# A change to a kernel

A Trainium2 kernel in Tile. Each change is traced through the code before it is run; then its result is given, and at the end why.

## The inputs

From the reference program:

~~~python
kernel_name = 'mk_adj_preln_d2_adj_512_650f68'
~~~

The reference program's inputs, by name, type and shape:

~~~text
x: float32 [2708, 512]
adj: float32 [2708, 2708]
L0_gnn_W: float32 [8, 512, 64]
L0_gnn_b: float32 [8, 64]
L0_gnn_a_self: float32 [8, 64]
L0_gnn_a_neigh: float32 [8, 64]
L1_gnn_W1: float32 [512, 64]
L1_gnn_W2: float32 [64, 64]
L1_gnn_W3: float32 [512, 64]
L1_gnn_U1: float32 [2, 512, 512]
L1_gnn_U2: float32 [2, 512, 512]
L1_gnn_U3: float32 [2, 512, 512]
L1_gnn_gamma: float32 [512]
L1_gnn_beta: float32 [512]
~~~

## The kernel

This version passes the check below. Parts that the changes do not touch are left out, as marked.

~~~python
import math
from contextlib import ExitStack
import concourse.bass as bass
import concourse.tile as tile
from concourse import mybir
from concourse.masks import make_identity
from concourse._compat import with_exitstack
# ... lines 8 to 13 stand in the diff
AX = mybir.AxisListType
PSUM = bass.MemoryType.PSUM
DRAM = bass.MemoryType.DRAM
PE = mybir.EngineType.PE
ACT = mybir.EngineType.Activation
DVE = mybir.EngineType.DVE
SP = mybir.EngineType.SP
P = 128
LEAKY_ALPHA = 0.2
LN_EPS = 1e-5
P_NUC = 0.9
X_LO = math.exp(-4.0)
# ... lines 26 to 35 stand in the diff
    tc: tile.TileContext,
    x: bass.AP,
    adj: bass.AP,
    adj_t: bass.AP,
    w_gat: bass.AP,
    b_gat: bass.AP,
    a_self: bass.AP,
    a_neigh: bass.AP,
    w1: bass.AP,
    w2: bass.AP,
# ... lines 46 to 52 left out
):
    nc = tc.nc
    N, D = x.shape
    H, _, DH = w_gat.shape
    DA = w1.shape[1]
    STEPS = u1.shape[0]
    assert D == H * DH == 512 and STEPS == 2 and DA == 64
    KD = D // P
    NT = -(-N // P)
    rows = [min(P, N - i * P) for i in range(NT)]
    cols = [slice(i * P, i * P + rows[i]) for i in range(NT)]
    NFULL = N // P
    NCH = -(-N // 512)
    CW = -(-(-(-N // NCH)) // 4) * 4
    chunks = [(c, min(c + CW, N)) for c in range(0, N, CW)]
    TG = 4
    tgroups = [list(range(g, min(g + TG, NT))) for g in range(0, NT, TG)]
    G = 2
    pairs = [list(range(g, min(g + G, NT))) for g in range(0, NT, G)]
    quads = [list(range(g, min(g + 2 * G, NT))) for g in range(0, NT, 2 * G)]
    dram = ctx.enter_context(tc.tile_pool(name="dram", bufs=1, space=DRAM))
    const = ctx.enter_context(tc.tile_pool(name="const", bufs=1))
    x1_d = dram.tile([N, D], F32, name="x1_d")
    y_d = dram.tile([N, D], F32, name="y_d")
    kq_d = dram.tile([P, N], F32, name="kq_d")
# ... lines 78 to 81 left out
    xfb_d = dram.tile([2, N, D], F32, name="xfb_d")
    xa_d = dram.tile([N, D], F32, name="xa_d")
    en_d = dram.tile([H, N], F32, name="en_d")
    ident = const.tile([P, P], F32, name="ident")
    make_identity(nc, ident)
    ident_b = const.tile([P, P], BF16, name="ident_b")
    nc.vector.tensor_copy(ident_b, ident)
    q_t = [const.tile([P, P], F32, name=f"q_t{i}") for i in range(2 * G)]
    for q in q_t:
        nc.gpsimd.memset(q, 0.0)
    nhalf = const.tile([P, 1], F32, name="nhalf")
    nc.vector.memset(nhalf, -0.5)
    rsum = const.tile([P, NT], F32, name="rsum")
    csum = const.tile([P, NT], F32, name="csum")
    rinv = const.tile([P, NT], F32, name="rinv")
    cinv = const.tile([P, NT], F32, name="cinv")
# ... lines 98 to 104 stand in the diff
        nc.vector.bn_stats(st[:pr], src)
# ... lines 106 to 112 stand in the diff
            nc.tensor.transpose(pt[:, k, :pr], src[:pr, k * P:(k + 1) * P], ident[:pr, :pr])
        dst = pool.tile([P, KD, P], F32, name=name)
        nc.scalar.copy(dst[:, :, :pr], pt[:, :, :pr])
        return dst
    C = 1.0 - LEAKY_ALPHA
    DV = DH + 1
    HG = 4
    hgroups = [list(range(g, min(g + HG, H))) for g in range(0, H, HG)]
    nchunks = [(c, min(c + 512, N)) for c in range(0, N, 512)]
    with ExitStack() as l0:
        big = l0.enter_context(tc.tile_pool(name="l0", bufs=1))
# ... lines 124 to 131 left out
        with tc.tile_pool(name="l0w", bufs=1) as wp, tc.tile_pool(name="l0p", bufs=2) as pp, \
                tc.tile_pool(name="l0ps", bufs=2, space=PSUM) as ps:
# ... lines 134 to 140 left out
            for i, vec in enumerate((a_self, a_neigh)):
                v_b = pp.tile([P, D], F32, name="v_b")
                nc.sync.dma_start(out=v_b, in_=row_bcast(vec, D))
                for k in range(KD):
                    prod = pp.tile([P, D], F32, name="prod")
                    nc.vector.tensor_mul(prod, w_sb[:, k, :], v_b)
                    nc.vector.tensor_reduce(wa[:, k, i * H:(i + 1) * H],
                                            prod.rearrange("p (h d) -> p h d", h=H),
                                            axis=AX.X, op=OP.add)
            hs = wp.tile([P, KD, NT], F32, name="hs")
            r_t = wp.tile([H, N], F32, name="r_t")
            for t in range(NT):
                pr = rows[t]
                xt = pp.tile([P, D], F32, name="xt", bufs=3)
                nc.sync.dma_start(out=xt[:pr], in_=x[cols[t], :])
                h = pp.tile([P, D], F32, name="h")
                layernorm(pp, xt[:pr], h[:pr], pr)
# ... lines 158 to 162 left out
                for k in range(KD):
                    nc.scalar.activation(h_t[:, k, :pr], pt[:, k, :pr], AF.Copy,
                                         accum_out=hs[:, k, t:t + 1])
# ... lines 166 to 177 left out
                nc.scalar.activation(fw[:pr, t, :, DH], pe[:pr], AF.Exp)
                nc.scalar.activation(kk[:pr, t, :], pe[:pr], AF.Exp, scale=-C)
                nc.scalar.activation(r_t[:, cols[t]], pr_t[:, :pr], AF.Exp, scale=C)
                nc.vector.tensor_mul(fw[:pr, t, :, :DH],
                                     pf[:pr].rearrange("p (h d) -> p h d", h=H),
                                     fw[:pr, t, :, DH:].to_broadcast([pr, H, DH]))
            nc.sync.dma_start(out=en_d, in_=r_t)
            hsum = wp.tile([P, KD], F32, name="hsum")
            nc.vector.tensor_reduce(hsum, hs, axis=AX.X, op=OP.add)
            psum_f = ps.tile([P, D], F32, name="pf")
            for k in range(KD):
                hsum_b = pp.tile([P, P], F32, name="hsum_b")
                nc.vector.tensor_copy(hsum_b, hsum[:, k:k + 1].to_broadcast([P, P]))
# ... lines 191 to 193 left out
        adjp = l0.enter_context(tc.tile_pool(name="l0adj", bufs=2))
        rbp = l0.enter_context(tc.tile_pool(name="l0r", bufs=2))
        tp = l0.enter_context(tc.tile_pool(name="l0t", bufs=10))
        work = l0.enter_context(tc.tile_pool(name="l0work", bufs=2))
        small = l0.enter_context(tc.tile_pool(name="l0small", bufs=3))
        ps_o = l0.enter_context(tc.tile_pool(name="l0pso", bufs=6, space=PSUM))
        ps_t = l0.enter_context(tc.tile_pool(name="l0pst", bufs=1, space=PSUM))
# ... lines 201 to 207 left out
        for ci, (n0, n1) in enumerate(nchunks):
            cw = n1 - n0
            tiles = [t for t in range(NT) if n0 <= t * P < n1]
# ... lines 211 to 215 left out
            for t in range(NT):
                pr = rows[t]
                a_c.append(adjp.tile([P, 512], F32, name="a_c", bufs=NT + 2))
                nc.sync.dma_start(out=a_c[t][:pr, :cw], in_=adj_t[cols[t], n0:n1])
                s_c = small.tile([P, 512], BF16, name="s_c", bufs=4)
                wide = min(512, NT * P - n0)
                if pr < P or cw < wide:
                    nc.gpsimd.memset(s_c, 0.0)
                nc.scalar.activation(s_c[:pr, :cw], a_c[t][:pr, :cw], AF.Copy,
                                     accum_out=cpart[:pr, t, ci:ci + 1])
# ... lines 226 to 228 left out
                nc.sync.dma_start(out=s_d[t * P:(t + 1) * P, n0:n0 + wide], in_=s_c[:, :wide])
            for t in tiles:
                row_sums(t)
            o_t = work.tile([DV, H, 512], F32, name="o_t", bufs=1)
            for grp in hgroups:
                po = [ps_o.tile([DV, 512], F32, name="po") for _ in grp]
                for t in range(NT):
                    pr = rows[t]
                    for i, hd in enumerate(grp):
                        e = tp.tile([P, 512], F32, name="e")
                        nc.vector.scalar_tensor_tensor(e[:pr, :cw], r_b[:pr, hd, :cw], kk[:pr, t, hd:hd + 1],
                                                       a_c[t][:pr, :cw], op0=OP.max, op1=OP.mult)
                        nc.tensor.matmul(po[i][:, :cw], lhsT=fw[:pr, t, hd, :], rhs=e[:pr, :cw],
                                         start=(t == 0), stop=(t == NT - 1))
                for i, hd in enumerate(grp):
                    nc.scalar.copy(o_t[:, hd, :cw], po[i][:, :cw])
            for t in tiles:
                pr = rows[t]
# ... lines 247 to 251 left out
                den = small.tile([P, H], F32, name="den")
                pos = []
                for g, grp in enumerate(hgroups):
                    pn = ps_t.tile([P, HG, DV], F32, name=f"pn{g}")
                    for i, hd in enumerate(grp):
                        nc.tensor.transpose(pn[:pr, i, :], o_t[:, hd, c0:c0 + pr], ident[:DV, :DV])
                    nc.vector.tensor_scalar(den[:pr, grp[0]:grp[-1] + 1], pn[:pr, :, DH],
                                            lone_n[:pr, t:t + 1], None, op0=OP.add)
                    pos.append(pn)
                rden = small.tile([P, H], F32, name="rden")
                nc.vector.reciprocal(rden[:pr], den[:pr])
                for pn, grp in zip(pos, hgroups):
                    s = slice(grp[0], grp[-1] + 1)
                    nc.vector.scalar_tensor_tensor(
                        o3[:pr, s, :], fsum.rearrange("p (h d) -> p h d", h=H)[:pr, s, :],
                        lone[:pr, t:t + 1], pn[:pr, :, :DH], op0=OP.mult, op1=OP.add)
                nc.gpsimd.tensor_mul(o3[:pr], o3[:pr], rden[:pr].unsqueeze(2).to_broadcast([pr, H, DH]))
                nc.gpsimd.tensor_add(o[:pr], o[:pr], b_b[:pr])
                nc.vector.scalar_tensor_tensor(o[:pr], o[:pr], 0.0, xt[:pr], op0=OP.max, op1=OP.add)
                nc.gpsimd.dma_start(out=x1_d[cols[t], :], in_=o[:pr])
        if NFULL:
            nc.vector.tensor_reduce(csum[:, :NFULL], cpart[:, :NFULL, :], axis=AX.X, op=OP.add)
        if NFULL < NT:
            nc.vector.tensor_reduce(csum[:rows[-1], NFULL:], cpart[:rows[-1], NFULL:, :], axis=AX.X, op=OP.add)
    for r, c0, c1 in [(P, 0, NFULL), (rows[-1], NFULL, NT)]:
        if c0 == c1:
            continue
        s = (slice(0, r), slice(c0, c1))
        for v, inv in ((rsum, rinv), (csum, cinv)):
            nc.vector.tensor_scalar(v[s], v[s], 1.0, 1e-12, op0=OP.add, op1=OP.max)
            nc.vector.reciprocal(inv[s], v[s])
        nc.vector.tensor_mul(ratio[s], cinv[s], rsum[s])
    kw = const.tile([P, KD, 2 * DA], F32, name="kw")
    with tc.tile_pool(name="w12", bufs=1) as wp, tc.tile_pool(name="w12ps", bufs=1, space=PSUM) as ps:
        nc.sync.dma_start(out=kw[:, :, :DA], in_=w3.rearrange("(k p) a -> p k a", p=P))
# ... lines 287 to 297 left out
            nc.tensor.matmul(pw[:, k], lhsT=w1_t[:, k], rhs=w2_sb, start=True, stop=True)
        nc.scalar.copy(kw[:, :, DA:], pw)
    def project(psum, v_t, t, dst):
        pr = rows[t]
        pk = psum.tile([P, KD, P], F32, name="t")
        for k in range(KD):
            nc.tensor.matmul(pk[:, 0, :pr], lhsT=kw[:, k, :], rhs=v_t[:, k, :pr],
                             start=(k == 0), stop=(k == KD - 1))
        nc.scalar.copy(dst, pk[:, 0, :pr])
# ... lines 307 to 325 stand in the diff
                nc.scalar.copy(q_t[t % (2 * G)][:DA, :rows[t]], self.kq_s[DA:2 * DA, cols[t]])
        def products(self):
            wide, small, ps_l = self.pools
            for t in self.grp:
                pr = rows[t]
                p = wide.tile([P, N], F32, name="p", bufs=4)
                for c0, c1 in chunks:
                    pl = ps_l.tile([P, 512], F32, name="t")
                    nc.tensor.matmul(pl[:pr, :c1 - c0], lhsT=q_t[t % (2 * G)][:, :pr], rhs=self.kq_s[:, c0:c1],
# ... lines 335 to 464 stand in the diff
            v.reciprocal(fr, cut)
            v.tensor_mul(over, over, fr)
            for i, pr in tiles:
                v.tensor_scalar(junk_b[:pr], ps_[i][:pr], cut[:pr, i:i + 1], None, op0=OP.is_equal)
                v.tensor_tensor_scan(ps_[i][:pr], junk_b[:pr], junk_b[:pr], 0.0, OP.add, OP.bypass)
                v.scalar_tensor_tensor(fr[:pr, i:i + 1], ps_[i][:pr, N - 1:N], 1.0, over[:pr, i:i + 1],
                                       op0=OP.add, op1=OP.subtract)
                v.scalar_tensor_tensor(junk_b[:pr], ps_[i][:pr], fr[:pr, i:i + 1], junk_b[:pr],
                                       op0=OP.is_ge, op1=OP.mult)
                v.scalar_tensor_tensor(keep[i][:pr], junk_b[:pr], 0.0, keep[i][:pr],
                                       op0=OP.is_equal, op1=OP.mult, accum_out=den[:pr, i:i + 1])
        def bisect():
            v.memset(ends[:, 0, 0], X_LO)
            v.memset(ends[:, 1, 0], X_HI)
            for _ in range(BISECT_STEPS):
                v.tensor_add(cur[:, 0], ends[:, 0, 0], ends[:, 1, 0])
                v.tensor_scalar(cur[:, 0], cur[:, 0], 0.5, None, op0=OP.mult)
                v.tensor_mul(th, cur[:, 0], cur[:, 0])
                v.tensor_mul(th, th, th)
                for i, pr in tiles:
                    v.scalar_tensor_tensor(junk_b[:pr], ps_[i][:pr], th[:pr, i:i + 1], ps_[i][:pr],
                                           op0=OP.is_ge, op1=OP.mult, accum_out=cur[:pr, 2, i:i + 1])
                v.tensor_tensor(side[:, 0], cur[:, 2], thr, op=OP.is_ge)
                v.tensor_tensor(side[:, 1], cur[:, 2], thr, op=OP.is_lt)
                v.copy_predicated(ends[:, 0, 0], side[:, 0], cur[:, 0])
                v.copy_predicated(ends[:, 1, 0], side[:, 1], cur[:, 0])
            v.tensor_mul(d, ends[:, :, 0], ends[:, :, 0])
            v.tensor_mul(d, d, d)
            half = junk.shape[1]
            for i, pr in tiles:
                v.scalar_tensor_tensor(keep[i][:pr], ps_[i][:pr], d[:pr, 1, i:i + 1], ps_[i][:pr],
                                       op0=OP.is_ge, op1=OP.mult, accum_out=over[:pr, i:i + 1])
                v.scalar_tensor_tensor(ps_[i][:pr], ps_[i][:pr], d[:pr, 0, i:i + 1], ps_[i][:pr],
                                       op0=OP.is_ge, op1=OP.mult)
                v.tensor_tensor(ps_[i][:pr], ps_[i][:pr], keep[i][:pr], op=OP.subtract)
                for c0 in range(0, N, half):
                    w = min(half, N - c0)
                    within = ps_[i][:pr, c0:c0 + w]
                    v.tensor_tensor_scan(junk[:pr, :w], within, within, over[:pr, i:i + 1], OP.add, OP.bypass)
                    v.tensor_copy(over[:pr, i:i + 1], junk[:pr, w - 1:w])
                    v.tensor_tensor(junk[:pr, :w], junk[:pr, :w], within, op=OP.subtract)
                    v.scalar_tensor_tensor(within, junk[:pr, :w], thr[:pr, i:i + 1], within,
# ... lines 507 to 534 stand in the diff
            what = what[0] | what[1] | what[2] | what[3]
# ... lines 536 to 551 stand in the diff
        big = pool.tile([P, D], F32, name="split_b")
        low = pool.tile([P, D], F32, name="split_l")
        nc.scalar.mul(big[:pr], x, 4097.0)
        eng.tensor_tensor(low[:pr], big[:pr], x, op=OP.subtract)
        eng.tensor_tensor(dst[:pr, 0], big[:pr], low[:pr], op=OP.subtract)
        nc.gpsimd.tensor_tensor(dst[:pr, 1], x, dst[:pr, 0].bitcast(F32), op=OP.subtract)
    def split_rows(pool, eng, x, t, to):
        hl = pool.tile([P, 2, D], F32R, name="split_hl")
        if rows[t] < P:
            nc.gpsimd.memset(hl.bitcast(F32), 0.0)
        split(pool, eng, x, hl, rows[t])
        nc.gpsimd.dma_start(out=to[t * P:(t + 1) * P], in_=hl.bitcast(F32))
    for s in range(STEPS):
        last = s == STEPS - 1
        with ExitStack() as st:
            big = st.enter_context(tc.tile_pool(name=f"s{s}big", bufs=1))
            wide = st.enter_context(tc.tile_pool(name=f"s{s}wide", bufs=2))
            sp = st.enter_context(tc.tile_pool(name=f"s{s}sp", bufs=4 if last else 3))
            work = st.enter_context(tc.tile_pool(name=f"s{s}work", bufs=2))
            up = st.enter_context(tc.tile_pool(name=f"s{s}u", bufs=4))
            parts = None if last else st.enter_context(tc.tile_pool(name=f"s{s}parts", bufs=1))
            small = st.enter_context(tc.tile_pool(name=f"s{s}small", bufs=2))
            ps_t = st.enter_context(tc.tile_pool(name=f"s{s}pst", bufs=2, space=PSUM))
            ps_a = st.enter_context(tc.tile_pool(name=f"s{s}psa", bufs=2, space=PSUM))
            ps_s = st.enter_context(tc.tile_pool(name=f"s{s}pss", bufs=1, space=PSUM))
            va = big.tile([P, NT, D], F32, name="va")
            kq_s = big.tile([P, N], F32, name="kq")
            if not last:
                for t in range(NT):
                    pr = rows[t]
                    x1 = work.tile([P, D], F32, name="xw", bufs=2)
                    nc.sync.dma_start(out=x1[:pr], in_=x1_d[cols[t], :])
                    layernorm(small, x1[:pr], va[:pr, t, :], pr)
# ... lines 585 to 588 left out
            else:
                h = (NT - NT % G - G) * P
                for c in (slice(0, h), slice(h, N)):
                    nc.sync.dma_start(out=kq_s[:, c], in_=kq_d[:, c])
                for t in range(NT):
                    nc.sync.dma_start(out=va[:rows[t], t, :], in_=xa_d[cols[t], :])
# ... lines 595 to 598 left out
            def part(half, b):
# ... lines 600 to 604 left out
                if last or first:
                    half[:] = [ps_s.tile([P, D], F32, name=f"q{i}") for i in range(len(quad))]
                hl_d = (fhl_d if first else bhl_d) if last else vhl_d
                cs = range(NT) if last else range(0, NT // 2) if first else range(NT // 2, NT)
                steps = []
                def product(c):
                    hl = sp.tile([P, 2, D], F32R, name="hl")
                    nc.sync.dma_start(out=hl.bitcast(F32), in_=hl_d[c * P:(c + 1) * P])
                    s_b = sp.tile([P, 2 * G * P], BF16, name="s_b", bufs=3)
                    nc.sync.dma_start(out=s_b[:, :w], in_=s_d[c * P:(c + 1) * P, quad[0] * P:quad[0] * P + w])
                    s_r = sp.tile([P, 2 * G * P], F32R, name="s_r", bufs=3 if last else 2)
                    nc.gpsimd.tensor_copy(s_r[:, :w], s_b[:, :w])
                    for j in range(len(quad)):
                        for h in range(2):
                            nc.tensor.matmul(half[j], lhsT=s_r[:, j * P:(j + 1) * P], rhs=hl[:, h],
                                             start=(c == 0 and h == 0), stop=(c == NT - 1 and h == 1))
                def scaled(t, ps, i, inv, to):
                    pr = rows[t]
                    x = work.tile([P, D], F32, name="xe")
                    nc.scalar.activation(x[:pr], ps[:pr], AF.Copy, scale=inv[:pr, t:t + 1])
                    nc.gpsimd.dma_start(out=xfb_d[i, cols[t], :], in_=x[:pr])
                    if not last:
                        split_rows(parts, nc.gpsimd, x[:pr], t, to)
                steps += [lambda c=c: product(c) for c in cs]
                if last or not first:
                    for j, t in enumerate(quad):
                        if first or not last:
                            steps.append(lambda j=j, t=t: scaled(t, half[j], 0, rinv, fhl_d))
                        if not first:
                            steps.append(lambda j=j, t=t: scaled(t, half[j], 1, cinv, bhl_d))
                return steps
            def diffused(grp):
                out_ = []
                for i in range(2):
                    for t in grp:
                        x = work.tile([P, D], F32, name=f"x{i}")
                        nc.sync.dma_start(out=x[:rows[t]], in_=xfb_d[i, cols[t], :])
                        out_.append(x)
                return out_[:len(grp)], out_[len(grp):]
            def attended(grp, keep, rden, fills, others, then):
                def turned(i, t, cs):
                    pr = rows[t]
                    pt = ps_t.tile([P, TG, P], F32, name="t")
                    at = work.tile([P, TG, P], F32, name="at")
                    for j, c in enumerate(cs):
                        nc.tensor.transpose(pt[:rows[c], j, :pr], keep[i][:pr, cols[c]], ident[:pr, :pr])
                    full = sum(rows[c] == P for c in cs)
                    for r, j0, j1 in ((P, 0, full), (rows[cs[-1]], full, len(cs))):
                        if j0 < j1:
                            nc.scalar.copy(at[:r, j0:j1, :pr], pt[:r, j0:j1, :pr])
                    return at
                steps = [(i, t, cs) for i, t in enumerate(grp) for cs in tgroups]
                at = turned(*steps[0])
                xa = []
                total = len(others)
# ... lines 660 to 667 stand in the diff
                        nc.tensor.matmul(pa[:pr], lhsT=at[:rows[c], j, :pr], rhs=va[:rows[c], c, :],
                                         start=(c == 0), stop=(c == NT - 1))
                    while others and len(others) * len(steps) > total * (len(steps) - 1 - n):
                        others.pop(0)()
                    if cs[-1] == NT - 1:
                        xa.append(work.tile([P, D], F32, name="xa"))
                        nc.scalar.activation(xa[i][:pr], pa[:pr], AF.Copy, scale=rden[:pr, i:i + 1])
                        if not last:
                            nc.gpsimd.dma_start(out=xa_d[cols[t], :], in_=xa[i][:pr])
                    at = nxt
                return xa, at
            def turned_rows(grp, v):
                return [transposed(up, ps_t, v[i], rows[t], "v_t") for i, t in enumerate(grp)]
            def mixed(grp, v_t, xb, xa):
                pz = [ps_a.tile([P, D], F32, name="a") for _ in grp]
                for n, u in enumerate((u1, u2, u3)):
                    nxt = turned_rows(grp, (xb, xa)[n]) if n < 2 else None
                    for k in range(KD):
                        u_k = up.tile([P, D], F32, name="u_k", bufs=4 if last else 3)
                        nc.sync.dma_start(out=u_k, in_=u[s, k * P:(k + 1) * P, :])
                        for i, t in enumerate(grp):
                            nc.tensor.matmul(pz[i][:rows[t]], lhsT=v_t[i][:, k, :rows[t]], rhs=u_k,
                                             start=(n == 0 and k == 0), stop=(n == 2 and k == KD - 1))
                    if n == 2 and not last:
                        for i, t in enumerate(grp):
                            kq = small.tile([P, P], F32, name="kq_t", bufs=1)
                            project(ps_t, v_t[i], t, kq[:, :rows[t]])
                            nc.gpsimd.dma_start(out=kq_d[:, cols[t]], in_=kq[:, :rows[t]])
                    v_t = nxt
                out_ = []
                for i, t in enumerate(grp):
                    pr = rows[t]
                    y = work.tile([P, D], F32, name="yo")
                    nc.scalar.copy(y[:pr], pz[i][:pr])
                    z = work.tile([P, D], F32, name="xw", bufs=2) if last else va[:, t, :]
                    if last:
                        nc.sync.dma_start(out=z[:pr], in_=y_d[cols[t], :])
                    nc.gpsimd.tensor_tensor(y[:pr], y[:pr], z[:pr], op=OP.add)
                    if not last:
                        nc.gpsimd.dma_start(out=y_d[cols[t], :], in_=y[:pr])
# ... lines 708 to 717 stand in the diff
                nc.gpsimd.dma_start(out=out[cols[t], :], in_=y[:pr])
            pools = (wide, small, ps_t)
            NP = len(pairs)
            with tc.manual_schedule(engines={PE, ACT, DVE, SP}):
# ... lines 722 to 728 stand in the diff
                lg[1].queries()
                for step in part(half, 0):
                    step()
                done = []
                ready = None
                for g in range(-1, NP):
                    fills = []
                    if g + 2 < NP:
                        lg[g + 2].products()
# ... lines 738 to 751 stand in the diff
                            xf, xb = diffused(pairs[g])
                            xa, v_t = attended(pairs[g], keep, rden, fills, others, lambda: turned_rows(pairs[g], xf))
                        for step in others:
                            step()
                        if g >= 0:
                            done.extend(mixed(pairs[g], v_t, xb, xa))
# ... lines 758 to 769 stand in the diff
_OUTS = [((2708, 512), 'float32')]
def kernel(**inputs):
    import numpy as _np
    import concourse.bacc as _bacc
    import concourse.tile as _tile
    from concourse import mybir as _mybir
    from concourse.bass_utils import run_bass_kernel_spmd as _run
    nc = _bacc.Bacc("TRN2", target_bir_lowering=False, num_devices=1)
    arrays, args = {}, []
    for name in _INS:
# ... lines 780 to 782 left out
        args.append(nc.dram_tensor(f"in_{name}_dram", a.shape, _mybir.dt.from_np(a.dtype), kind="ExternalInput").ap())
    for i, (shape, dtype) in enumerate(_OUTS):
        dt = _mybir.dt.from_np(_np.dtype(dtype))
        args.append(nc.dram_tensor(f"out_{i}_dram", shape, dt, kind="ExternalOutput").ap())
    with _tile.TileContext(nc) as tc:
        kernel_body(tc, *args)
# ... lines 789 to 791 left out
~~~

## The check

Each version is built for the chip and then run in the instruction-level simulator with its race detector on. The run must end, and the outputs must be finite and agree with the reference within bounds. A version can fail by a data race, a semaphore race, a deadlock, NaN or inf, wrong values, a read of memory that it has not written, or a refusal by the build. The simulator fills memory that was never written with NaN and refuses most reads of bytes that still belong to an earlier tile. Tile gives a tile its slot at its first write; tiles of one tag take their slots in the order in which the code first writes them, while other ready work may be reordered; a deadlock over slots is found when the kernel is built.

## Change 1, to the kernel above

~~~diff
--- before.py
+++ after.py
@@ -8,6 +8,7 @@
 F32 = mybir.dt.float32
 BF16 = mybir.dt.bfloat16
 I32 = mybir.dt.int32
+U8 = mybir.dt.uint8
 F32R = mybir.dt.float32r
 AF = mybir.ActivationFunctionType
 OP = mybir.AluOpType
@@ -26,10 +27,13 @@
 X_HI = 1.003
 BISECT_STEPS = 28
 GUESS = ((0.715, -0.82, 0.4), (0.711, -0.798, 0.392))
+ABOUT = (0.9, 1.0, 1.1)
 CURVE = 0.4
-AIM = 4.0
 CAP = 0.06
-EVALS = (4, 7)
+AIM = (4.0, 8.0)
+ROUNDS = (2, 4)
+MORE_ROUNDS = 3
+NEXT = (8, 16)
 @with_exitstack
 def kernel_body(
     ctx: ExitStack,
@@ -98,7 +102,7 @@
     ratio = const.tile([P, NT], F32, name="ratio")
     def row_bcast(ap, n):
         return bass.AP(tensor=ap.tensor, offset=ap.offset, ap=[[0, P], [1, n]])
-    def layernorm(pool, src, dst, pr):
+    def layernorm(pool, src, dst, pr, later=False):
         st = pool.tile([P, 6], F32, name="ln_st")
         mv = pool.tile([P, 2], F32, name="ln_mv")
         rs = pool.tile([P, 1], F32, name="ln_rs")
@@ -106,7 +110,11 @@
         nc.vector.bn_aggr(mv[:pr], st[:pr])
         nc.gpsimd.tensor_scalar(rs[:pr], mv[:pr, 1:2], LN_EPS, None, op0=OP.add)
         nc.gpsimd.tensor_tensor(rs[:pr], rs[:pr], nhalf[:pr], OP.pow)
-        nc.vector.tensor_scalar(dst, src, mv[:pr, 0:1], rs[:pr], op0=OP.subtract, op1=OP.mult)
+        def scale():
+            nc.vector.tensor_scalar(dst, src, mv[:pr, 0:1], rs[:pr], op0=OP.subtract, op1=OP.mult)
+        if later:
+            return scale
+        scale()
     def transposed(pool, psum, src, pr, name):
         pt = psum.tile([P, KD, P], F32, name="t")
         for k in range(KD):
@@ -307,19 +315,14 @@
     sides = const.tile([P, 2, G], F32, name="sides")
     nc.vector.memset(sides[:, 0], 0.0)
     nc.vector.memset(sides[:, 1], 1.0)
-    guess = const.tile([P, STEPS], F32, name="guess")
+    powers = const.tile([P, STEPS, 2, G], F32, name="powers")
     for s in range(STEPS):
-        nc.vector.memset(guess[:, s:s + 1], GUESS[s][2])
+        for i in range(2):
+            nc.vector.memset(powers[:, s, i], GUESS[s][i])
+    NA = len(ABOUT)
     class Logits:
         def __init__(self, pools, s, grp, kq_s):
             self.pools, self.s, self.grp, self.kq_s = pools, s, grp, kq_s
-            _, small, _ = pools
-            self.tot = small.tile([P, G], F32, name="tot")
-            self.half = small.tile([P, 2, G], F32, name="half")
-            self.x0 = small.tile([P, G], F32, name="x0")
-            if any(rows[t] < P for t in grp) or len(grp) < G:
-                nc.gpsimd.memset(self.tot, 1.0)
-                nc.gpsimd.memset(self.half, 1.0)
             self.p = []
         def queries(self):
             for t in self.grp:
@@ -335,130 +338,168 @@
                                      start=True, stop=True)
                     nc.scalar.copy(p[:pr, c0:c1], pl[:pr, :c1 - c0])
                 self.p.append(p)
-        def exp(self):
+        def exp(self, looks=True):
             _, small, _ = self.pools
+            gp = nc.gpsimd
+            grp = self.grp
+            self.tot = small.tile([P, G], F32, name="tot")
+            self.half = small.tile([P, G], F32, name="half")
+            self.pts = small.tile([P, NA, 3, G], F32, name="pts")
+            self.th = small.tile([P, NA, G], F32, name="th_a")
+            self.thr, self.top, self.cap = (small.tile([P, G], F32, name=n) for n in ("thr", "top", "cap"))
+            self.nth = small.tile([P, NA, G], F32, name="nth", bufs=1)
+            self.above = small.tile([P, NA, G], F32, name="above", bufs=1)
+            self.signs = small.tile([P, NA, G], F32, name="signs", bufs=1)
+            self.ragged = any(rows[t] < P for t in grp) or len(grp) < G
+            if self.ragged:
+                for x in (self.tot, self.half, self.above, self.signs, self.pts):
+                    nc.gpsimd.memset(x, 1.0)
             nmx = small.tile([P, 2, G], F32, name="nmx1")
             for i, t in enumerate(self.grp):
                 pr = rows[t]
                 nc.vector.tensor_reduce(nmx[:pr, 0, i:i + 1], self.p[i][:pr], axis=AX.X, op=OP.max, negate=True)
-            def root(i, pr, p, j):
-                if j == 0:
-                    nc.scalar.mul(nmx[:pr, 1, i:i + 1], nmx[:pr, 0, i:i + 1], 0.5)
-                w = slice(0, N // 2) if j == 0 else slice(N // 2, N)
-                junk = small.tile([P, N // 2], BF16, name="junk_h", bufs=1)
-                nc.scalar.activation(junk[:pr, :w.stop - w.start], p[:pr, w], AF.Exp, scale=0.5,
-                                     bias=nmx[:pr, 1, i:i + 1], accum_out=self.half[:pr, j, i:i + 1])
-            def full(i, pr, p):
-                nc.scalar.activation(p[:pr], p[:pr], AF.Exp, bias=nmx[:pr, 0, i:i + 1],
+            def over(i, func, **kw):
+                pr = rows[self.grp[i]]
+                junk = small.tile([P, N], U8, name="junk_a", bufs=1)
+                nc.scalar.activation(junk[:pr], self.p[i][:pr], func, **kw)
+            def root(i, pr):
+                nc.scalar.mul(nmx[:pr, 1, i:i + 1], nmx[:pr, 0, i:i + 1], 0.5)
+                over(i, AF.Exp, scale=0.5, bias=nmx[:pr, 1, i:i + 1], accum_out=self.half[:pr, i:i + 1])
+            def full(i, pr):
+                nc.scalar.activation(self.p[i][:pr], self.p[i][:pr], AF.Exp, bias=nmx[:pr, 0, i:i + 1],
                                      accum_out=self.tot[:pr, i:i + 1])
-            def guess_x():
-                lt = small.tile([P, G], F32, name="lt")
-                lh = small.tile([P, G], F32, name="lh")
-                ga, gb, _ = GUESS[self.s]
-                nc.gpsimd.tensor_tensor(self.half[:, 0], self.half[:, 0], self.half[:, 1], op=OP.add)
-                nc.scalar.activation(lt, self.tot, AF.Ln)
-                nc.scalar.activation(lh, self.half[:, 0], AF.Ln)
-                nc.scalar.mul(lt, lt, ga)
-                for i in range(G):
-                    nc.scalar.activation(lh[:, i:i + 1], lh[:, i:i + 1], AF.Identity, scale=gb, bias=lt[:, i:i + 1])
-                nc.scalar.activation(self.x0, lh, AF.Exp, bias=guess[:, self.s:self.s + 1])
+            def points():
+                x0 = small.tile([P, 2, G], F32, name="x0")
+                gp.tensor_tensor(x0[:, 0], self.tot, powers[:, self.s, 0], op=OP.pow)
+                gp.tensor_tensor(x0[:, 1], self.half, powers[:, self.s, 1], op=OP.pow)
+                gp.tensor_tensor(x0[:, 0], x0[:, 0], x0[:, 1], op=OP.mult)
+                gp.tensor_scalar(x0[:, 0], x0[:, 0], math.exp(GUESS[self.s][2]), X_LO * 1.5, op0=OP.mult, op1=OP.max)
+                for j, m in enumerate(ABOUT):
+                    gp.tensor_scalar(self.pts[:, j, 0], x0[:, 0], m, 0.9995, op0=OP.mult, op1=OP.min)
+                gp.tensor_tensor(self.th, self.pts[:, :, 0], self.pts[:, :, 0], op=OP.mult)
+                gp.tensor_tensor(self.th, self.th, self.th, op=OP.mult)
+                gp.tensor_scalar(self.nth, self.th, -1.0, None, op0=OP.mult)
+                gp.tensor_scalar(self.thr, self.tot, P_NUC, None, op0=OP.mult)
+                gp.tensor_scalar(self.top, self.tot, 1.0 + CURVE, None, op0=OP.mult)
+                gp.tensor_scalar(self.cap, self.tot, CAP, None, op0=OP.mult)
+            def masses():
+                gp.tensor_scalar(self.signs, self.signs, 0.5, 0.5 * N, op0=OP.mult, op1=OP.add)
+                gp.tensor_tensor(self.signs, self.signs, self.th, op=OP.mult)
+                gp.tensor_tensor(self.pts[:, :, 2], self.signs, self.above, op=OP.add)
             steps = []
             for i, t in enumerate(self.grp):
-                args = (i, rows[t], self.p[i])
-                steps += [lambda a=args: root(*a, 0), lambda a=args: root(*a, 1), lambda a=args: full(*a)]
-            return steps + [guess_x]
-    def search(lg, evals, early, late):
-        (wide, small, _), grp, ps_, tot, x0 = lg.pools, lg.grp, lg.p, lg.tot, lg.x0
+                steps += [lambda a=(i, rows[t]): root(*a), lambda a=(i, rows[t]): full(*a)]
+            steps.append(points)
+            if looks:
+                for i, t in enumerate(self.grp):
+                    for j in range(NA):
+                        for func, to in ((AF.Relu, self.above), (AF.Sign, self.signs)):
+                            def look(i=i, j=j, pr=rows[t], func=func, to=to):
+                                over(i, func, bias=self.nth[:pr, j, i:i + 1], accum_out=to[:pr, j, i:i + 1])
+                            steps.append(look)
+                steps.append(masses)
+            return steps
+    def search(lg, looked, early, late):
+        (wide, small, _), grp, ps_, tot, thr, s = lg.pools, lg.grp, lg.p, lg.tot, lg.thr, lg.s
         v = nc.vector
+        nx = NEXT[s]
         tiles = [(i, rows[t]) for i, t in enumerate(grp)]
-        ragged = any(pr < P for _, pr in tiles) or len(tiles) < G
         junk = wide.tile([P, -(-N // 4) * 2], F32, name="junk", bufs=1)
         junk_b = junk.bitcast(BF16)[:, :N]
         keep = [wide.tile([P, N], F32, name="keep") for _ in tiles]
         def vec(name, *shape, dtype=F32):
-            return small.tile([P, *shape, G], dtype, name=name)
-        thr = vec("thr")
-        v.tensor_scalar(thr, tot, P_NUC, None, op0=OP.mult)
+            return small.tile([P, *shape, G], dtype, name=name, bufs=1)
         ends = vec("ends", 2, 3)
         cur = vec("cur", 3)
         th = vec("th")
         g0 = vec("g0")
-        top = vec("top")
-        if ragged:
+        if lg.ragged:
             v.memset(cur, 0.0)
-        v.tensor_scalar(cur[:, 0], x0, X_LO * 1.5, 0.99, op0=OP.max, op1=OP.min)
-        v.tensor_mul(th, cur[:, 0], cur[:, 0])
-        v.tensor_mul(th, th, th)
-        v.tensor_scalar(top, tot, 1.0 + CURVE, None, op0=OP.mult)
-        cap = vec("cap")
-        v.tensor_scalar(cap, tot, CAP, None, op0=OP.mult)
-        def aim(dst):
-            v.scalar_tensor_tensor(dst, th, AIM, cap, op0=OP.mult, op1=OP.min)
+        def aim(dst, th):
+            v.scalar_tensor_tensor(dst, th, AIM[s], lg.cap, op0=OP.mult, op1=OP.min)
             v.scalar_tensor_tensor(dst, tot, 1.0 - P_NUC + CURVE, dst, op0=OP.mult, op1=OP.add)
             v.reciprocal(dst, dst)
-        aim(g0)
+        def mass(i, pr, th, dst):
+            v.scalar_tensor_tensor(junk_b[:pr], ps_[i][:pr], th, ps_[i][:pr],
+                                   op0=OP.is_ge, op1=OP.mult, accum_out=dst)
+        if not looked:
+            for j in range(NA):
+                for i, pr in tiles:
+                    mass(i, pr, lg.th[:pr, j, i:i + 1], lg.pts[:pr, j, 2, i:i + 1])
+        aim(g0, lg.th[:, NA // 2])
         v.tensor_scalar(ends[:, 0, 1], tot, CURVE, None, op0=OP.mult)
-        v.tensor_copy(ends[:, 1, 1], top)
+        v.tensor_copy(ends[:, 1, 1], lg.top)
         v.reciprocal(ends[:, :, 1], ends[:, :, 1])
         v.tensor_tensor(ends[:, :, 1], ends[:, :, 1], g0.unsqueeze(1).to_broadcast([P, 2, G]), op=OP.subtract)
         v.memset(ends[:, 0, 0], X_LO)
         v.memset(ends[:, 1, 0], X_HI)
         v.tensor_copy(ends[:, 0, 2], tot)
         v.memset(ends[:, 1, 2], 0.0)
+        pg = lg.pts[:, :, 1]
+        v.tensor_tensor(pg, lg.top.unsqueeze(1).to_broadcast([P, NA, G]), lg.pts[:, :, 2], op=OP.subtract)
+        v.reciprocal(pg, pg)
+        v.tensor_tensor(pg, pg, g0.unsqueeze(1).to_broadcast([P, NA, G]), op=OP.subtract)
+        below = vec("below", 2, NA, dtype=I32)
+        for e, order, op in ((0, range(NA), OP.is_ge), (1, reversed(range(NA)), OP.is_lt)):
+            v.tensor_scalar(below[:, e], pg, 0.0, None, op0=op)
+            for j in order:
+                v.copy_predicated(ends[:, e], below[:, e, j].unsqueeze(1).to_broadcast([P, 3, G]), lg.pts[:, j])
         side = vec("side", 2, dtype=I32)
         d = vec("d", 2)
         fr = vec("fr")
-        for it in range(evals):
-            if it == 2 and evals > 4:
-                v.tensor_copy(fr, g0)
-                aim(g0)
-                v.tensor_tensor(fr, fr, g0, op=OP.subtract)
-                v.tensor_tensor(ends[:, :, 1], ends[:, :, 1], fr.unsqueeze(1).to_broadcast([P, 2, G]), op=OP.add)
-            for i, pr in tiles:
-                v.scalar_tensor_tensor(junk_b[:pr], ps_[i][:pr], th[:pr, i:i + 1], ps_[i][:pr],
-                                       op0=OP.is_ge, op1=OP.mult, accum_out=cur[:pr, 2, i:i + 1])
-            v.tensor_tensor(fr, top, cur[:, 2], op=OP.subtract)
-            v.reciprocal(fr, fr)
-            v.tensor_tensor(cur[:, 1], fr, g0, op=OP.subtract)
-            v.scalar_tensor_tensor(side, cur[:, 1].unsqueeze(1).to_broadcast([P, 2, G]), 0.0, sides,
-                                   op0=OP.is_ge, op1=OP.not_equal)
-            v.copy_predicated(ends, side.unsqueeze(2).to_broadcast([P, 2, 3, G]),
-                              cur.unsqueeze(1).to_broadcast([P, 2, 3, G]))
-            if it == 1:
-                early()
-            if it == evals - 1:
-                break
-            v.tensor_tensor(d, ends[:, 1, 0:2], ends[:, 0, 0:2], op=OP.subtract)
-            if evals > 4:
+        def rounds(n, aim_at=()):
+            for it in range(n):
+                v.tensor_tensor(d, ends[:, 1, 0:2], ends[:, 0, 0:2], op=OP.subtract)
                 v.tensor_scalar(d[:, 1], d[:, 1], -1e-12, None, op0=OP.min)
-            v.reciprocal(fr, d[:, 1])
-            v.tensor_mul(fr, fr, ends[:, 0, 1])
-            v.tensor_scalar(fr, fr, -0.95, -0.05, op0=OP.max, op1=OP.min)
-            v.tensor_mul(fr, fr, d[:, 0])
-            v.tensor_tensor(cur[:, 0], ends[:, 0, 0], fr, op=OP.subtract)
-            v.tensor_mul(th, cur[:, 0], cur[:, 0])
+                v.reciprocal(fr, d[:, 1])
+                v.tensor_mul(fr, fr, ends[:, 0, 1])
+                v.tensor_scalar(fr, fr, -0.95, -0.05, op0=OP.max, op1=OP.min)
+                v.tensor_mul(fr, fr, d[:, 0])
+                v.tensor_tensor(cur[:, 0], ends[:, 0, 0], fr, op=OP.subtract)
+                v.tensor_mul(th, cur[:, 0], cur[:, 0])
+                v.tensor_mul(th, th, th)
+                if it in aim_at:
+                    v.tensor_copy(fr, g0)
+                    aim(g0, th)
+                    v.tensor_tensor(fr, fr, g0, op=OP.subtract)
+                    v.tensor_tensor(ends[:, :, 1], ends[:, :, 1], fr.unsqueeze(1).to_broadcast([P, 2, G]), op=OP.add)
+                for i, pr in tiles:
+                    mass(i, pr, th[:pr, i:i + 1], cur[:pr, 2, i:i + 1])
+                v.tensor_tensor(fr, lg.top, cur[:, 2], op=OP.subtract)
+                v.reciprocal(fr, fr)
+                v.tensor_tensor(cur[:, 1], fr, g0, op=OP.subtract)
+                v.scalar_tensor_tensor(side, cur[:, 1].unsqueeze(1).to_broadcast([P, 2, G]), 0.0, sides,
+                                       op0=OP.is_ge, op1=OP.not_equal)
+                v.copy_predicated(ends, side.unsqueeze(2).to_broadcast([P, 2, 3, G]),
+                                  cur.unsqueeze(1).to_broadcast([P, 2, 3, G]))
+                if it == 0 and aim_at is not None and not begun:
+                    begun.append(early())
+        begun = []
+        rounds(ROUNDS[s], (0,) if s else ())
+        low = vec("low", dtype=I32)
+        short = vec("short", dtype=I32)
+        kept = vec("kept", 2)
+        def choose():
+            v.tensor_tensor(low, ends[:, 0, 2], thr, op=OP.is_lt)
+            v.tensor_copy(kept[:, 0], ends[:, 1, 0])
+            v.tensor_copy(kept[:, 1], ends[:, 1, 2])
+            v.copy_predicated(kept[:, 0], low, ends[:, 0, 0])
+            v.copy_predicated(kept[:, 1], low, ends[:, 0, 2])
+            v.tensor_mul(th, kept[:, 0], kept[:, 0])
             v.tensor_mul(th, th, th)
-        low = vec("low", dtype=I32)
-        kept = vec("kept", 2)
-        v.tensor_tensor(low, ends[:, 0, 2], thr, op=OP.is_lt)
-        v.tensor_copy(kept[:, 0], ends[:, 1, 0])
-        v.tensor_copy(kept[:, 1], ends[:, 1, 2])
-        v.copy_predicated(kept[:, 0], low, ends[:, 0, 0])
-        v.copy_predicated(kept[:, 1], low, ends[:, 0, 2])
-        v.tensor_mul(th, kept[:, 0], kept[:, 0])
-        v.tensor_mul(th, th, th)
-        mass = kept[:, 1]
-        v8 = small.tile([P, G, 8], F32, name="v8")
-        s8 = small.tile([P, G, 8], F32, name="s8")
+        choose()
+        vn = small.tile([P, G, nx], F32, name="vn", bufs=1)
+        sn = small.tile([P, G, nx], F32, name="sn", bufs=1)
         cut = vec("cut")
-        den = vec("den1")
+        den = small.tile([P, G], F32, name="den1")
         over = vec("over")
-        flag = small.tile([P, 32], F32, name="flag")
-        flag_t = small.tile([P, 32], F32, name="flag_t")
-        flag_i = small.tile([P, 1], I32, name="flag_i")
-        if ragged:
-            v.memset(v8, 1.0)
-            v.memset(s8, 1.0)
+        tied = vec("tied")
+        flag = small.tile([P, 32], F32, name="flag", bufs=1)
+        flag_t = small.tile([P, 32], F32, name="flag_t", bufs=1)
+        flag_i = small.tile([P, 4], I32, name="flag_i", bufs=1)
+        if lg.ragged:
+            v.memset(vn, 1.0)
+            v.memset(sn, 1.0)
             v.memset(den, 1.0)
         def ties():
             v.tensor_tensor(over, den, thr, op=OP.subtract)
@@ -507,28 +548,41 @@
                                            op0=OP.is_lt, op1=OP.mult)
                 v.scalar_tensor_tensor(keep[i][:pr], keep[i][:pr], 1.0, ps_[i][:pr],
                                        op0=OP.mult, op1=OP.add, accum_out=den[:pr, i:i + 1])
-        def finish(again):
+        def finish(go):
             for i, pr in tiles:
                 v.scalar_tensor_tensor(keep[i][:pr], ps_[i][:pr], th[:pr, i:i + 1], ps_[i][:pr],
                                        op0=OP.is_lt, op1=OP.mult)
-                v.max(v8[:pr, i], keep[i][:pr])
-                v.tensor_tensor_scan(s8[:pr, i], v8[:pr, i], v8[:pr, i], mass[:pr, i:i + 1], OP.add, OP.bypass)
-            v.tensor_tensor(s8, s8, v8, op=OP.subtract)
-            v.tensor_tensor(s8, s8, thr.unsqueeze(2).to_broadcast([P, G, 8]), op=OP.is_lt)
-            v.scalar_tensor_tensor(s8, s8, 0.0, v8, op0=OP.is_equal, op1=OP.add)
-            v.tensor_reduce(cut, s8, axis=AX.X, op=OP.min)
+                for e in range(0, nx, 8):
+                    if e:
+                        v.match_replace(keep[i][:pr], vn[:pr, i, e - 8:e], keep[i][:pr], 0.0)
+                    v.max(vn[:pr, i, e:e + 8], keep[i][:pr])
+                v.tensor_tensor_scan(sn[:pr, i], vn[:pr, i], vn[:pr, i], kept[:pr, 1, i:i + 1], OP.add, OP.bypass)
+            v.tensor_tensor(fr, sn[:, :, nx - 1], thr, op=OP.is_lt)
+            v.tensor_mul(fr, fr, thr)
+            v.tensor_tensor(sn, sn, vn, op=OP.subtract)
+            v.tensor_tensor(sn, sn, thr.unsqueeze(2).to_broadcast([P, G, nx]), op=OP.is_lt)
+            rest = small.tile([P, G, nx], F32, name="rest", bufs=1)
+            v.scalar_tensor_tensor(rest, sn, 0.0, vn, op0=OP.is_equal, op1=OP.mult)
+            v.scalar_tensor_tensor(sn, sn, 0.0, vn, op0=OP.is_equal, op1=OP.add)
+            v.tensor_reduce(cut, sn, axis=AX.X, op=OP.min)
+            v.tensor_tensor(rest, rest, cut.unsqueeze(2).to_broadcast([P, G, nx]), op=OP.is_equal)
+            v.tensor_reduce(tied, rest, axis=AX.X, op=OP.max)
             for i, pr in tiles:
                 v.scalar_tensor_tensor(keep[i][:pr], ps_[i][:pr], cut[:pr, i:i + 1], ps_[i][:pr],
                                        op0=OP.is_ge, op1=OP.mult, accum_out=den[:pr, i:i + 1])
             v.memset(flag, 0.0)
+            v.scalar_tensor_tensor(short, fr, 1.0 - 1e-5, den, op0=OP.mult, op1=OP.is_gt)
+            v.tensor_tensor(fr, vn[:, :, nx - 1], cut, op=OP.is_lt)
+            v.tensor_scalar(fr, fr, 1e-5, 1.0, op0=OP.mult, op1=OP.add)
+            v.tensor_mul(fr, fr, thr)
             v.tensor_tensor(over, den, cut, op=OP.subtract)
-            v.tensor_tensor(over, over, thr, op=OP.is_ge)
-            v.scalar_tensor_tensor(fr, thr, 1.0 - 2e-6, den, op0=OP.mult, op1=OP.is_gt)
-            v.scalar_tensor_tensor(over, fr, 3.0, over, op0=OP.mult, op1=OP.max)
+            v.tensor_tensor(over, over, fr, op=OP.is_ge)
+            v.tensor_tensor(over, over, tied, op=OP.max)
+            v.scalar_tensor_tensor(over, short, 3.0, over, op0=OP.mult, op1=OP.max)
             for i, pr in tiles:
                 v.tensor_tensor(flag[:pr, 0:1], flag[:pr, 0:1], over[:pr, i:i + 1], op=OP.max)
             v.transpose(flag_t, flag)
-            v.tensor_reduce(flag_i, flag_t, axis=AX.X, op=OP.max)
+            v.tensor_reduce(flag_i[:, 0:1], flag_t, axis=AX.X, op=OP.max)
             what = [nc.values_load(flag_i[q * 32:q * 32 + 1, 0:1], engines=[DVE], min_val=0, max_val=3,
                                    skip_runtime_bounds_check_because="maximum of flags of 0, 1 and 3")
                     for q in range(4)]
@@ -536,16 +590,19 @@
             for arm in tc.Switch({DVE: what - (what >> 1)}, 3):
                 if arm == 1:
                     ties()
-                elif arm == 2 and not again:
-                    v.scalar_tensor_tensor(low, thr, 1.0 - 2e-6, den, op0=OP.mult, op1=OP.is_gt)
-                    v.copy_predicated(th, low, v8[:, :, 7])
-                    v.copy_predicated(mass, low, den)
-                    finish(True)
+                elif arm == 2 and go == 0:
+                    rounds(MORE_ROUNDS)
+                    choose()
+                    finish(1)
+                elif arm == 2 and go == 1:
+                    v.copy_predicated(th, short, vn[:, :, nx - 1])
+                    v.copy_predicated(kept[:, 1], short, den)
+                    finish(2)
                 elif arm == 2:
                     bisect()
         late()
-        finish(False)
-        rden = vec("rden1")
+        finish(0)
+        rden = small.tile([P, G], F32, name="rden1")
         v.reciprocal(rden, den)
         return keep, rden
     def split(pool, eng, x, dst, pr):
@@ -660,8 +717,10 @@
                 for n, (i, t, cs) in enumerate(steps):
                     pr = rows[t]
                     nxt = turned(*steps[n + 1]) if n + 1 < len(steps) else then()
-                    if fills and n + 1 >= len(tgroups):
-                        fills.pop(0)()
+                    if n >= 2:
+                        for step in fills[:2]:
+                            step()
+                        del fills[:2]
                     if cs[0] == 0:
                         pa = ps_a.tile([P, D], F32, name="a")
                     for j, c in enumerate(cs):
@@ -708,10 +767,13 @@
                     out_.append((t, y))
                 return out_
             def normed(t, y):
+                scale = layernorm(small, y[:rows[t]], y[:rows[t]], rows[t], later=True)
+                return lambda: stored(t, y, scale)
+            def stored(t, y, scale):
                 pr = rows[t]
                 x1 = work.tile([P, D], F32, name="xw", bufs=2)
                 nc.sync.dma_start(out=x1[:pr], in_=x1_d[cols[t], :])
-                layernorm(small, y[:pr], y[:pr], pr)
+                scale()
                 nc.gpsimd.tensor_mul(y[:pr], y[:pr], g_b[:pr])
                 nc.gpsimd.tensor_add(y[:pr], y[:pr], be_b[:pr])
                 nc.gpsimd.tensor_add(y[:pr], y[:pr], x1[:pr])
@@ -722,7 +784,7 @@
                 lg = [Logits(pools, s, grp, kq_s) for grp in pairs[:1]]
                 lg[0].queries()
                 lg[0].products()
-                for step in lg[0].exp():
+                for step in lg[0].exp(looks=False):
                     step()
                 half = []
                 lg += [Logits(pools, s, grp, kq_s) for grp in pairs[1:2]]
@@ -738,14 +800,14 @@
                     if g + 3 < NP:
                         lg.append(Logits(pools, s, pairs[g + 3], kq_s))
                         lg[g + 3].queries()
-                    if last:
-                        for t, y in done:
-                            normed(t, y)
+                    norms = [normed(t, y) for t, y in done] if last else []
                     done = []
                     others = part(half, g + 2)
                     def early(g=g):
                         if g + 2 < NP:
                             fills.extend(lg[g + 2].exp())
+                        for rest in norms:
+                            rest()
                     def late(g=g):
                         if g >= 0:
                             keep, rden = ready
@@ -758,12 +820,14 @@
                         for step in fills:
                             step()
                     if g + 1 < NP:
-                        ready = search(lg[g + 1], EVALS[s], early, late)
+                        ready = search(lg[g + 1], g >= 0, early, late)
                     else:
+                        for rest in norms:
+                            rest()
                         late()
                 if last:
-                    for t, y in done:
-                        normed(t, y)
+                    for rest in [normed(t, y) for t, y in done]:
+                        rest()
 _INS = ['x', 'adj', 'adj_t', 'L0_gnn_W', 'L0_gnn_b', 'L0_gnn_a_self', 'L0_gnn_a_neigh',
         'L1_gnn_W1', 'L1_gnn_W2', 'L1_gnn_W3', 'L1_gnn_U1', 'L1_gnn_U2', 'L1_gnn_U3',
         'L1_gnn_gamma', 'L1_gnn_beta']
~~~

### Trace

1. The hunks in order.
- Constants: `U8`, `ABOUT` (NA=3), `AIM`, `ROUNDS`=(2,4), `MORE_ROUNDS`, `NEXT`=(8,16).
- `layernorm(later=True)` defers the last DVE op; tags `ln_mv`, `ln_rs` live longer.
- `powers` [P,2,2,G] replaces `guess`; `tot` and `half` move from `__init__` to `exp`.
- `exp`: new tags `pts`, `th_a` (bufs 2), `nth`, `above`, `signs`, `junk_a` (bufs 1, U8 [P,N]); `thr`, `top`, `cap` (bufs 2) move here from `search`; the guess moves to GpSimd; Relu and Sign passes with `accum_out`.
- `search`: every `vec` tag gets bufs=1; `below`, `rounds`, `choose`, `vn`, `sn`, `flag_i` [P,4].
- `finish(go)`: `match_replace`, `rest` allocated inside, `tied`, `short`, three levels of Switch.
- `attended`: two fills per step from n=2.
- `normed` splits into statistics and `stored`.
- Main loop: `looks=False` for pair 0, `norms` run in `early`, `search(..., g >= 0, ...)`.

2. Sizes. N=2708, NT=22, rows[21]=20, NP=11, six tgroups, so `attended` has 12 steps. Only pair 10 is ragged. `junk_a` takes 2708 bytes per partition, equal to the old `junk_h` (1354×2). The other small tags grow by tens of bytes each and many drop to one buffer, so growth is small.

3. Who writes `pts[:, j, 2]` before `search` reads it? The loop starts at g=-1 with `search(lg[0], False)`, which runs `mass(...)` into `lg.pts[:pr, j, 2, i:i+1]`. Its `early` extends `fills` with `lg[1].exp()` (looks on), and `late` ends with `for step in fills: step()`. So `masses` of lg[1] is traced before `search(lg[1], True)` at g=0. At g=8 lg[10] is prepared and g=9 searches it. Slice 0 comes from `points`; slice 1 from `v.tensor_tensor(pg, ...)` before `copy_predicated` reads `lg.pts[:, j]`. All three slices have writers.

4. Fill count with looks: 4 + 1 + 2×3×2 + 1 = 18. Steps n=2..11 take 20, in list order: root, full, root, full, points, looks, masses. `root` reads the logits before `full` overwrites them, and looks follow `full` and `points`.

5. Slots of bufs-2 tags. lg[g+2].exp is called in `early`, inside search(g+1). Live then are lg[g+1] and lg[g+2]; lg[g] was last read in `finish` of search(g), already traced. Two slots suffice. `rden1` of pair g is read by `attended` in `late` of search(g+1), before the next is written.

6. Slots of bufs-1 tags `nth`, `above`, `signs`. Last reader is `masses` of lg[g+1], run in iteration g-1; the next write comes in iteration g. For lg[0] with looks off, `above` and `signs` are allocated and never touched (pair 0 is not ragged), and `nth` is written, never read. A slot is given at first write, so `above` and `signs` hold nothing; whether the builder objects to an untouched tile the Trainium skill does not say. The ragged memsets for lg[10] wait only on `masses` of lg[9], an earlier GpSimd instruction.

7. `vec` tags with bufs=1: all writes and reads are on DVE within one search, and the last read sits in `finish` (for `below`, ahead of it), before the next search's first write. `den1` and `rden1` keep two buffers.

8. `rest = small.tile(..., name="rest", bufs=1)` inside `finish`. `finish(0)` writes it and last reads it at `tensor_reduce(tied, rest, ...)`, before the Switch. `finish(1)` then allocates a second `rest` inside arm 2, needing the same slot. Every access to the first tile precedes the Switch on DVE, so no cycle shows in the printed lines; how a release crosses an arm boundary the Trainium skill does not say. A refusal or deadlock here is possible, not shown.

9. Deferred layernorm in the last step. `done` holds two tiles; `norms` writes `ln_st`, `ln_mv`, `ln_rs` twice, filling both slots, and `early` runs both `scale()` calls in the same iteration. At g=10 the `else` branch runs them; the tail runs the last pair. Tag `yo` (2 slots) is released by the stores in `early`, ahead of `mixed` in `late`. Tag `xw`: `x1` loads alternate with their readers. On DVE, `scale` waits on GpSimd's `pow`, which depends only on `bn_aggr`. No cycle. `early` fires once: `aim_at` is `()` or `(0,)`, not None, and `begun.append(early())` leaves `[None]`, non-empty, so `rounds` inside an arm skips it.

10. Ragged pair, partitions 20..127 of column 1. tot=half=above=signs=1. `masses` gives (0.5+1354)·th+1; x0=exp(0.4) clips to 0.9995, mass about 1353; `pg`=1/(1.4−1353)−g0 is finite and negative. Upper end takes the point; `cur[:,2]` stays 0; d[:,1] is clamped below −1e-12. `vn`, `sn`, `den` are memset 1.0, and `tied`, `short`, `cut`, `fr` are written over all partitions. `flag` takes only `[:pr]`. Everything stays finite.

11. Mass by looks: sum relu(p−th) + th·(N+sum sign)/2 equals the mass at or above th, apart from half counts at equality. This holds only if the accumulator sums fp32 results, not the U8 output: Sign gives −1 and Relu fractions. The Trainium skill, "ScalarE activation tables: per-element evaluation and per-set limits", states that the accumulator adds the fp32 results. The same U8 `junk_a` serves `root`. The tile is never read. The Trainium skill, "ScalarE: Activation LUTs", lists relu among the fillers in every set; for Sign's set membership the compiler places a load where needed.

12. Rounding of that mass. th·count plus the excess carries relative error near 1e-7·√N, and feeds `kept[:, 1]`, so `cut` may be off at a near-tie. `den` is recomputed by DVE from the entries themselves. `short` catches den below thr(1−1e-5) when 8 or 16 entries ran out; `over` catches den−cut ≥ thr(1+1e-5). The tolerance went from 2e-6 to 1e-5: a borderline row may gain or lose one entry of size `cut`, a small effect on that row.

13. Ends. `below[:,0]` ascending leaves the highest point with pg≥0; `below[:,1]` descending the lowest with pg<0. g0 aims slightly short of thr, so a low end with mass below thr is picked by `low` in `choose`. Shapes [P,3,G] agree. For s=1, `aim(g0, th)` shifts both ends alike.

14. `match_replace` in place for nx=16: `vn[:, i, 0:8]` is written by the preceding `max`; both inputs start at partition 0; `keep` is rewritten afterwards. `tied` is 1 when an unkept candidate equals `cut`; unkept zeros differ from a positive cut. Flags stay 0, 1, 3. In arm go==1, `th` takes the last candidate and mass `den`; when short, cut equals that candidate, so they match.

15. GpSimd operands are all SBUF and partition-aligned; `pow` on positive `tot`, `half`. Tile supplies the waits. `flag_i[:, 0:1]` is the column loaded.

16. Weighing. No fault is certain. Possible: builder behaviour for `rest` across arms and for untouched tiles (deadlock or refusal), then borderline values. The riskiest new access is `pts[:, j, 2]`, closed by `steps.append(masses)` and by `if not looked`. The forecast is a pass.

Verdict before the run: it passes the check (chance of passing: 62 in 100).

### Result

The version passed the check.

## Why change 1 passed

A near version deadlocked:

~~~text
DeadlockException: Deadlock detected!
Tile above_14827 (needed by I-16244, InstActivation from kernel.py::364) is waiting for a slot of tag 'above' (without tag= or offset=, a tile's tag is its name) of pool 's0small' (bufs=1); all of that tag's slots are held by above_15961.
Tile keep_15972 (needed by I-16609, InstTensorScalarPtr from kernel.py::553) is waiting for a slot of tag 'keep' (without tag= or offset=, a tile's tag is its name) of pool 's0wide' (bufs=2); all of that tag's slots are held by keep_14837, keep_15971.
[cut]
~~~

From that version to this one (the hunks that bear on the fault; 2 others are left out):

~~~diff
--- before.py
+++ after.py
@@ -324,17 +324,4 @@
         def __init__(self, pools, s, grp, kq_s):
             self.pools, self.s, self.grp, self.kq_s = pools, s, grp, kq_s
-            _, small, _ = pools
-            self.tot = small.tile([P, G], F32, name="tot")
-            self.half = small.tile([P, G], F32, name="half")
-            self.pts = small.tile([P, NA, 3, G], F32, name="pts")
-            self.th = small.tile([P, NA, G], F32, name="th_a")
-            self.thr, self.top, self.cap = (small.tile([P, G], F32, name=n) for n in ("thr", "top", "cap"))
-            self.nth = small.tile([P, NA, G], F32, name="nth", bufs=1)
-            self.above = small.tile([P, NA, G], F32, name="above", bufs=1)
-            self.signs = small.tile([P, NA, G], F32, name="signs", bufs=1)
-            self.ragged = any(rows[t] < P for t in grp) or len(grp) < G
-            if self.ragged:
-                for x in (self.tot, self.half, self.above, self.signs, self.pts):
-                    nc.gpsimd.memset(x, 1.0)
             self.p = []
         def queries(self):
@@ -355,4 +342,17 @@
             _, small, _ = self.pools
             gp = nc.gpsimd
+            grp = self.grp
+            self.tot = small.tile([P, G], F32, name="tot")
+            self.half = small.tile([P, G], F32, name="half")
+            self.pts = small.tile([P, NA, 3, G], F32, name="pts")
+            self.th = small.tile([P, NA, G], F32, name="th_a")
+            self.thr, self.top, self.cap = (small.tile([P, G], F32, name=n) for n in ("thr", "top", "cap"))
+            self.nth = small.tile([P, NA, G], F32, name="nth", bufs=1)
+            self.above = small.tile([P, NA, G], F32, name="above", bufs=1)
+            self.signs = small.tile([P, NA, G], F32, name="signs", bufs=1)
+            self.ragged = any(rows[t] < P for t in grp) or len(grp) < G
+            if self.ragged:
+                for x in (self.tot, self.half, self.above, self.signs, self.pts):
+                    nc.gpsimd.memset(x, 1.0)
             nmx = small.tile([P, 2, G], F32, name="nmx1")
             for i, t in enumerate(self.grp):
~~~

The weak place is tag `above`, which has `bufs=1` and, for the ragged pair 10 alone, an early first write: `nc.gpsimd.memset(x, 1.0)`. The deciding rule is Tile's: a tile takes its slot at its first write and holds it until its last access. The message shows the holder.

In the near version the memset stood in `__init__`. `lg.append(Logits(...))` builds lg[10] at g=7, before `early` calls `lg[g + 2].exp()` for lg[9]. The memset took the only slot. lg[9]'s Relu activation then waited for it, while the holder is freed only by `masses` of lg[10], whose looks come at g=8, behind the stuck activation on ScalarE under `manual_schedule`. The message fits: above_14827, needed by activation I-16244, waits on the higher-numbered above_15961. The message names no pair, but only pair 10 runs the memset, and the looks run in the order of the pairs, so the later tile that holds the slot is lg[10]'s and the waiting one lg[9]'s. The wait of keep_15972 likely follows, since `attended` needs ScalarE copies queued behind that activation before it frees a `keep`.

The kernel before the change also set `tot` and `half` in `__init__`, but those tags had two slots.

The passing version moves allocation and memset into `exp`. lg[10]'s memset is traced in `early` at g=8, after `masses` of lg[9] in `late` at g=7. First writes of `above` and `signs` then follow the order of use. A chip run: not run.

The trace in hindsight. Step 6 decided it: lg[10]'s memset of `above` follows `masses` of lg[9]. Step 16 ranked `pts[:, j, 2]` riskiest instead.

False steps:
- Step 6, "Last reader is `masses`": `nth` is last read by the looks.
- Step 6, "wait only on `masses` of lg[9]": the memsets of `tot` and `pts` also need lg[8]'s slots, freed by VectorE reads in `search` at g=7.
- Step 12, "den−cut ≥ thr(1+1e-5)": only where `vn[:, :, nx - 1]` is below `cut`; otherwise the bound is thr.
- Step 12, "The tolerance went from 2e-6 to 1e-5": that holds for the test of `den` below `thr`; the test of den−cut against `thr` had no tolerance before.
- Step 10, "x0=exp(0.4)": that is s=0 only; `GUESS[1][2]` is 0.392, which clips to 0.9995 as well.

The build accepted untouched tiles (step 6) and `rest` inside an arm (step 8). Step 11's U8 output passed in the simulator only. Step 12's error size was a guess.

To carry over. When a change adds a `bufs=1` tag to an object built iterations ahead of its use, find each tile's first write, including a memset that only the ragged group runs. Check that it is traced after the last access to the previous tile of that tag.
